# A change to a kernel

A Trainium2 kernel in raw Bass. Each change is traced through the code before it is run; then its result is given, and at the end why.

## The inputs

The reference program's inputs, by name, type and shape:

~~~text
dense_ctx: float32 [512, 16]
ids: int32 [512, 27]
tbl_0: float32 [1250, 128]
tbl_1: float32 [1000, 128]
tbl_2: float32 [12500, 128]
tbl_3: float32 [1250, 128]
tbl_4: float32 [125000, 128]
tbl_5: float32 [1000, 128]
tbl_6: float32 [12500, 128]
tbl_7: float32 [1000, 128]
tbl_8: float32 [1000, 128]
tbl_9: float32 [1250, 128]
tbl_10: float32 [1000, 128]
tbl_11: float32 [12500, 128]
tbl_12: float32 [12500, 128]
tbl_13: float32 [12500, 128]
tbl_14: float32 [12500, 128]
tbl_15: float32 [1250, 128]
tbl_16: float32 [1000, 128]
tbl_17: float32 [1000, 128]
tbl_18: float32 [1250, 128]
tbl_19: float32 [12500, 128]
tbl_20: float32 [12500, 128]
tbl_21: float32 [1250, 128]
tbl_22: float32 [1250, 128]
tbl_23: float32 [1250, 128]
tbl_24: float32 [1250, 128]
tbl_25: float32 [1000, 128]
tbl_26: float32 [1250, 128]
W_top1: float32 [367, 512]
b_top1: float32 [512]
W_top2: float32 [512, 256]
b_top2: float32 [256]
W_top3: float32 [256, 1]
~~~

## The kernel

This version passes the check below. Lines that stand in the diff are not repeated here, as marked.

~~~python
from contextlib import ExitStack
import concourse.bass as bass
import concourse.mybir as mybir
import numpy as np
FP32 = mybir.dt.float32
FP32R = mybir.dt.float32r
INT32 = mybir.dt.int32
ALU = mybir.AluOpType
ACT = mybir.ActivationFunctionType
P = 128
BATCH = 512
DIM = 128
ROWS = [1250, 1000, 12500, 1250, 125000, 1000, 12500, 1000, 1000, 1250, 1000, 12500, 12500, 12500,
        12500, 1250, 1000, 1000, 1250, 12500, 12500, 1250, 1250, 1250, 1250, 1000, 1250]
NF = len(ROWS)
DENSE = 16
# ... lines 17 to 23 stand in the diff
CHUNKS = [ROWS[f] // CHUNK for f in SELECTED]
MAX_CHUNKS = max(CHUNKS)
FIRST_CHUNK = [sum(CHUNKS[:k]) for k in range(NS + 1)]
FIRST_ONEHOT = [FIRST_CHUNK[k] - k for k in range(NS + 1)]
CHUNK_OF = [FIRST_CHUNK[k] + c for k in range(NS) for c in range(CHUNKS[k] - 1)]
SIZES = sorted(set(CHUNKS))
PER_BANK = 4
LOOKUP_GROUPS = [list(range(g, min(g + PER_BANK, NL))) for g in range(0, NL, PER_BANK)]
# ... lines 32 to 77 stand in the diff
    def add(*steps):
        for step in steps:
            if step[0] == "gram" and step[2] == 0:
                while lookups and lookups[0][1] <= step[1]:
                    order.append(lookups.pop(0))
            order.append(step)
    def add_lookups():
        order.append(lookups.pop(0))
    for k in range(NS):
        add(("select", k))
# ... lines 88 to 102 stand in the diff
def tower(nc, dense, ids, ids_rows, tables, w1, b1, w2, b2, w3, out):
# ... lines 104 to 139 stand in the diff
        ids_in = sem("ids_in")
        gathered = [[sem(f"gathered_{t}_{g}") for g in range(NG)] for t in range(TILES)]
        table_in = [sem(f"table_in_{r}") for r in range(RAW_RING)]
        ids_all_in = [sem(f"ids_all_in_{r}") for r in range(IDS_RING)]
        w_in = sem("w_in")
        dense_in = [sem(f"dense_in_{t}") for t in range(2)]
# ... lines 146 to 151 stand in the diff
        negated = sem("negated")
        onehot_done = sem("onehot_done")
        distance_done = sem("distance_done")
        last_done = sem("last_done")
        chunk_used = sem("chunk_used")
        transposed = sem("transposed")
        lookups_read = sem("lookups_read")
        selected_read = sem("selected_read")
# ... lines 160 to 165 stand in the diff
        featsT_done = sem("featsT_done")
        l1_full = sem("l1_full")
        h1_done = sem("h1_done")
        l2_full = sem("l2_full")
        h2_done = sem("h2_done")
# ... lines 171 to 181 stand in the diff
            def load_selected(k):
                f, n = SELECTED[k], CHUNKS[k]
                if k >= IDS_RING:
                    sp.wait_ge(onehot_done, FIRST_ONEHOT[k - IDS_RING + 1])
                    sp.wait_ge(distance_done, k - IDS_RING + 1)
                sp.dma_start(ids_all[:, k % IDS_RING, :],
                             ids_rows[f:f + 1, :].broadcast_to([CHUNK, BATCH])).then_inc(ids_all_in[k % IDS_RING], 16)
# ... lines 189 to 204 stand in the diff
                if t >= 2:
                    sp.wait_ge(featsT_full, t - 1)
                sp.dma_start(feats[:, t % 2, NPAIRS:FEATURES], dense[t * P:(t + 1) * P, :]).then_inc(dense_in[t % 2], 16)
            load_dense(0)
# ... lines 209 to 214 stand in the diff
            sp.dma_start(out.rearrange("n o -> o n"), y_sb[:, :]).then_inc(out_done, 16)
            sp.wait_ge(out_done, 16)
        @block.gpsimd
        def _(pool):
            for n, chunks in enumerate(SIZES):
# ... lines 220 to 239 stand in the diff
                n, r = CHUNKS[k], k % TABLE_RING
# ... lines 241 to 256 stand in the diff
            for k in range(BY_SCALAR):
                f, n = SELECTED[k], CHUNKS[k]
                act.dma_start(raw[:, k, 0:n * DIM], tables[f].rearrange("(p c) d -> p (c d)", c=n)).then_inc(table_in[k], 16)
# ... lines 260 to 274 stand in the diff
            for n, chunks in enumerate(SIZES):
                act.activation(minus_last[:, n:n + 1], number[:, n, chunks - 1:chunks], ACT.Copy,
                               scale=-1.0).then_inc(negated, 1)
            act.wait_ge(negated, len(SIZES))
            select_last(0)
            for step in SCHEDULE:
                if step[0] == "select":
                    if step[1] + 1 < NS:
                        select_last(step[1] + 1)
                    read_selected(step[1])
                    if step[1] + 2 < NS:
                        split_hi(step[1] + 2)
                elif step[0] == "transpose":
                    read_lookups(step[1], step[2])
                elif step[0] == "gram":
# ... lines 290 to 298 stand in the diff
                    act.wait_ge(w_in, 16 * 5)
                    if t:
                        act.wait_ge(l2_full, K3 * t)
                    for m in range(K2):
                        if m % 2 == 0:
                            act.wait_ge(l1_full, 2 * t + m // 2 + 1)
                        act.activation(h1T[:, m * P:(m + 1) * P], mlp[:, m // 2, (m % 2) * P:(m % 2 + 1) * P],
                                       ACT.Relu, bias=b1_sb[:, m:m + 1]).then_inc(h1_done, 1)
                elif step[0] == "layer2":
                    t = step[1]
                    if t:
                        act.wait_ge(l3_full, t)
                    for m in range(K3):
                        act.wait_ge(l2_full, K3 * t + m + 1)
                        act.activation(h2T[:, m * P:(m + 1) * P], mlp[:, m, 0:P], ACT.Relu,
                                       bias=b2_sb[:, m:m + 1]).then_inc(h2_done, 1)
        @block.vector
        def _(dve):
            dve.wait_ge(setup, SETUP)
            for n, chunks in enumerate(SIZES):
# ... lines 319 to 327 stand in the diff
                for c in range(CHUNKS[k] - 1):
                    n = FIRST_ONEHOT[k] + c
                    if n >= ONEHOT_RING:
                        dve.wait_ge(chunk_used, CHUNK_OF[n - ONEHOT_RING] + 1)
# ... lines 332 to 339 stand in the diff
                    if step[1] == 0:
# ... lines 341 to 374 stand in the diff
                    dve.wait_ge(featsT_full, t + 1)
                    if t:
                        dve.wait_ge(l1_full, 2 * t)
                    dve.tensor_copy(featsT[:, :], mlp[:, 0, 0:K1 * P]).then_inc(featsT_done, 1)
                elif step[0] == "layer3":
                    t = step[1]
                    dve.wait_ge(l3_full, t + 1)
                    dve.tensor_copy(y_sb[:, t * P:(t + 1) * P], mlp[0:1, 0, 0:P]).then_inc(y_done, 1)
        @block.tensor
        def _(pe):
            pe.wait_ge(setup, SETUP)
            def keep_busy(times):
                for _ in range(times):
                    pe.matmul(mlp[:, 1, 0:P], identity[:, :], identity[:, :], start=True, stop=True)
            keep_busy(WARM_UP)
            for step in SCHEDULE:
                kind, t = step[0], step[1]
                if kind == "select":
# ... lines 393 to 402 stand in the diff
                            return onehot_last[:, k % 2, :]
# ... lines 404 to 448 stand in the diff
                        pe.wait_ge(y_done, t)
# ... lines 450 to 456 stand in the diff
                        keep_busy(KEEP_BUSY)
                elif kind == "layer1":
                    pe.wait_ge(w_in, 16 * 5)
                    pe.wait_ge(featsT_done, t + 1)
                    for m in range(K2):
                        for k in range(K1):
                            last = pe.matmul(mlp[:, m // 2, (m % 2) * P:(m % 2 + 1) * P], w1_sb[:, k, m * P:(m + 1) * P],
                                             featsT[:, k * P:(k + 1) * P], start=(k == 0), stop=(k == K1 - 1))
                        if m % 2:
                            last.then_inc(l1_full, 1)
                elif kind == "layer2":
                    for m in range(K3):
                        for k in range(K2):
                            pe.wait_ge(h1_done, K2 * t + max(k + 1, 2))
                            last = pe.matmul(mlp[:, m, 0:P], w2_sb[:, k, m * P:(m + 1) * P],
                                             h1T[:, k * P:(k + 1) * P], start=(k == 0), stop=(k == K2 - 1))
                        last.then_inc(l2_full, 1)
                elif kind == "layer3":
                    for k in range(K3):
                        pe.wait_ge(h2_done, K3 * t + k + 1)
                        last = pe.matmul(mlp[0:1, 0, 0:P], w3_sb[:, k:k + 1], h2T[:, k * P:(k + 1) * P],
                                         start=(k == 0), stop=(k == K3 - 1))
                    last.then_inc(l3_full, 1)
def kernel(**inputs):
    import concourse.bacc as bacc
    from concourse.bass_utils import run_bass_kernel_spmd
    def columns(v):
        return np.ascontiguousarray(np.asarray(v).reshape(-1, P).T)
    w1 = np.asarray(inputs["W_top1"])
    w1_rows = np.zeros((K1 * P, H1), w1.dtype)
    w1_rows[:FEATURES] = w1[feature_rows()]
    ids = np.ascontiguousarray(inputs["ids"])
    arrays = {
        "in_dense": np.ascontiguousarray(inputs["dense_ctx"]),
        "in_ids": np.ascontiguousarray(ids.reshape(TILES, P, NF).transpose(1, 0, 2)),
        "in_ids_rows": np.ascontiguousarray(ids.T),
        **{f"in_tbl_{f}": np.ascontiguousarray(inputs[f"tbl_{f}"]) for f in range(NF)},
        "in_w1": w1_rows,
        "in_b1": columns(inputs["b_top1"]),
        "in_w2": np.ascontiguousarray(inputs["W_top2"]),
        "in_b2": columns(inputs["b_top2"]),
        "in_w3": columns(inputs["W_top3"]),
    }
    nc = bacc.Bacc("TRN2", target_bir_lowering=False, num_devices=1)
    dram = {name: nc.dram_tensor(name, a.shape, mybir.dt.from_np(a.dtype), kind="ExternalInput").ap()
            for name, a in arrays.items()}
    y = nc.dram_tensor("out_y", (BATCH, 1), FP32, kind="ExternalOutput").ap()
    tower(nc, dram["in_dense"], dram["in_ids"], dram["in_ids_rows"], [dram[f"in_tbl_{f}"] for f in range(NF)],
          dram["in_w1"], dram["in_b1"], dram["in_w2"], dram["in_b2"], dram["in_w3"], y)
    return run_bass_kernel_spmd(nc, [arrays], core_ids=[0]).results[0]["out_y"]
~~~

## The check

Each version is built for the chip and then run in the instruction-level simulator with its race detector on. The run must end, and the outputs must be finite and agree with the reference within bounds. A version can fail by a data race, a semaphore race, a deadlock, NaN or inf, wrong values, a read of memory that it has not written, or a refusal by the build. The simulator fills memory that was never written with NaN and refuses most reads of bytes that still belong to an earlier tile.

## Change 1, to the kernel above

~~~diff
--- before.py
+++ after.py
@@ -17,7 +17,7 @@
 H1, H2 = 512, 256
 TILES = BATCH // P
 CHUNK = 125
-SELECTED = sorted(sorted(range(NF), key=lambda f: (ROWS[f], f))[:9], key=lambda f: (ROWS[f], f))
+SELECTED = sorted(sorted(range(NF), key=lambda f: (ROWS[f], f))[:10], key=lambda f: (ROWS[f], f))
 LOOKED_UP = [f for f in range(NF) if f not in SELECTED]
 SLOTS = LOOKED_UP + SELECTED
 NS, NL = len(SELECTED), len(LOOKED_UP)
@@ -32,46 +32,67 @@
 NG = len(LOOKUP_GROUPS)
 QUAD = 32
 SIDE = P // QUAD
-USED = (SIDE - 1) * QUAD + NF
 GROUPS = P // SIDE
-STEP_GROUPS = 8
+STEP_GROUPS = 4
 STEPS = GROUPS // STEP_GROUPS
+HALF_STEPS = STEPS // 2
 WIDTH = 4
 def pack_plan():
-    copies, pairs = [], []
+    steps, pairs = [], []
     blocks = range(1, NF, WIDTH)
     for b0 in blocks:
         rows = min(WIDTH, NF - b0)
-        copies.append((b0 * QUAD, QUAD, rows, b0))
+        steps.append(("rectangle", b0, rows, b0))
         pairs += [(a, b) for b in range(b0, b0 + rows) for a in range(b0)]
     for r in range(1, WIDTH):
         inner = [b0 for b0 in blocks if b0 + r < NF]
-        copies.append(((1 + r) * QUAD + 1, WIDTH * (QUAD + 1), len(inner), r))
+        steps.append(("triangles", r, len(inner), r))
         pairs += [(b0 + x, b0 + r) for b0 in inner for x in range(r)]
-    return copies, pairs
-COPIES, PAIRS = pack_plan()
+    return steps, pairs
+def pair_views(square, kind, at, count, width):
+    if kind == "rectangle":
+        ba = square[:, at * QUAD:(at + count) * QUAD].rearrange("p (r x) -> p r x", x=QUAD)
+        ab = square[:, 0:width * QUAD].rearrange("p (x r) -> p r x", r=QUAD)
+        return ba[:, :, 0:width], ab[:, at:at + count, :]
+    diagonal = WIDTH * (QUAD + 1)
+    first = (1 + at) * QUAD + 1
+    ba = square[:, first:first + diagonal * count].rearrange("p (i y) -> p i y", y=diagonal)
+    first = QUAD + 1 + at
+    ab = square[:, first:first + diagonal * count].rearrange("p (i y) -> p i y", y=diagonal)
+    ab = ab[:, :, 0:WIDTH * QUAD].rearrange("p i (x y) -> p i x y", y=QUAD)
+    return ba[:, :, 0:width], ab[:, :, 0:width, 0]
+PACKING, PAIRS = pack_plan()
 NPAIRS = NF * (NF - 1) // 2
 FEATURES = NPAIRS + DENSE
 K1 = -(-FEATURES // P)
 K2, K3 = H1 // P, H2 // P
-WRITTEN = [sum(count * width for _, _, count, width in COPIES[:n]) for n in range(len(COPIES) + 1)]
-COPIES_OF = [min(n for n, w in enumerate(WRITTEN) if w >= min((k + 1) * P, NPAIRS)) for k in range(K1)]
-ROOM = max(first + step * count for first, step, count, _ in COPIES)
+WRITTEN = [sum(count * width for *_, count, width in PACKING[:n]) for n in range(len(PACKING) + 1)]
+PACKED_BY = [min(n for n, w in enumerate(WRITTEN) if w >= min((k + 1) * P, NPAIRS)) for k in range(K1)]
+ROOM = WIDTH * (QUAD + 1) * -(-NF // WIDTH) + 2 * QUAD + 1
 WARM_UP = 10
 KEEP_BUSY = 4
 LATE = 1
-SPREAD = [1, 1, 1, 2]
-ONEHOT_RING = 10
+SPREAD = {0: [1] * 5 + [0] * 3, 1: [1] * 5 + [0] * 3, 2: [1] * 5 + [0] * 3, 3: [0] * 8}
+MLP_AT = {1: {4: ["features"], 5: ["layer1"], 6: ["layer2"], 7: ["layer3"]},
+          2: {4: ["features"], 5: ["layer1"], 6: ["layer2"], 7: ["layer3"]},
+          3: {-1: ["features", "layer1", "layer2", "layer3"]}}
+ACT_QUADS = [2] * 8
+ONEHOT_RING = 7
 RAW_RING = 3
 TABLE_RING = 2
 BY_SCALAR = 2
 IDS_RING = 3
+ROWS_RING = 7
 def feature_rows():
     at = []
     for a, b in PAIRS:
         i, j = sorted((SLOTS[a], SLOTS[b]))
         at.append(j * (j - 1) // 2 + i)
     return at + list(range(NPAIRS, FEATURES))
+def act_blocks(n):
+    return n // STEPS * sum(ACT_QUADS) + sum(ACT_QUADS[:n % STEPS])
+def dve_blocks(n):
+    return SIDE * n - act_blocks(n)
 def schedule():
     lookups = [("transpose", t, g) for t in range(TILES) for g in range(NG)]
     order = []
@@ -88,15 +109,14 @@
         if k >= LATE:
             add_lookups()
     for t in range(TILES):
+        during = MLP_AT.get(t, {})
+        add(*[(stage, t - 1) for stage in during.get(-1, [])])
         for c in range(STEPS):
             add(("gram", t, c))
-            for _ in range(SPREAD[c]):
+            for _ in range(SPREAD[t][c]):
                 if lookups and lookups[0][1] <= t + 1:
                     add_lookups()
-            if t == TILES - 1:
-                add(*[[("features", t - 1)], [("layer1", t - 1)], [], [("layer2", t - 1), ("layer3", t - 1)]][c])
-            elif t:
-                add(("features layer1 layer2 layer3".split()[c], t - 1))
+            add(*[(stage, t - 1) for stage in during.get(c, [])])
     add(*[(stage, TILES - 1) for stage in ("features", "layer1", "layer2", "layer3")])
     return order
 SCHEDULE = schedule()
@@ -104,36 +124,41 @@
     with ExitStack() as ctx:
         def sb(name, shape, dt=FP32):
             return ctx.enter_context(nc.sbuf_tensor(name, shape, dt))
+        selecting = ExitStack()
+        def sel(name, shape, dt=FP32):
+            return selecting.enter_context(nc.sbuf_tensor(name, shape, dt))
         def ps(name, shape):
             return ctx.enter_context(nc.psum_tensor(name, shape, FP32))
         def sem(name):
             return ctx.enter_context(nc.semaphore(name))
         ids_sb = sb("ids_sb", [P, TILES, NF], INT32)
-        rows_sb = sb("rows_sb", [P, TILES, NL, DIM])
-        ids_all = sb("ids_all", [CHUNK, IDS_RING, BATCH], INT32)
-        raw = sb("raw", [CHUNK, RAW_RING, MAX_CHUNKS * DIM])
-        hi = sb("hi", [CHUNK, TABLE_RING, MAX_CHUNKS * DIM], FP32R)
-        lo = sb("lo", [CHUNK, TABLE_RING, MAX_CHUNKS * DIM], FP32R)
-        onehot = sb("onehot", [CHUNK, ONEHOT_RING, BATCH], FP32R)
-        onehot_last = sb("onehot_last", [CHUNK, 2, BATCH], FP32R)
-        distance = sb("distance", [CHUNK, BATCH])
-        number_i = sb("number_i", [CHUNK, 2, MAX_CHUNKS], INT32)
-        number = sb("number", [CHUNK, 2, MAX_CHUNKS])
-        minus_last = sb("minus_last", [CHUNK, 2])
-        embT = sb("embT", [P, TILES, GROUPS, SIDE, QUAD])
+        rows_sb = sb("rows_sb", [P, ROWS_RING, PER_BANK, DIM])
+        embT = sb("embT", [P, TILES, GROUPS, 2, SIDE, QUAD], FP32R)
         identity = sb("identity", [P, P])
-        blocks = sb("blocks", [P, GROUPS, NF])
+        zero = sb("zero", [P, 1])
+        feats = sb("feats", [P, 2, K1 * P])
+        y_sb = sb("y_sb", [1, BATCH])
+        w3_sb = sb("w3_sb", [P, K3])
+        b1_sb = sb("b1_sb", [P, K2])
+        b2_sb = sb("b2_sb", [P, K3])
+        ids_all = sel("ids_all", [CHUNK, IDS_RING, BATCH], INT32)
+        raw = sel("raw", [CHUNK, RAW_RING, MAX_CHUNKS * DIM])
+        hi = sel("hi", [CHUNK, TABLE_RING, MAX_CHUNKS * DIM], FP32R)
+        lo = sel("lo", [CHUNK, TABLE_RING, MAX_CHUNKS * DIM], FP32R)
+        onehot = sel("onehot", [CHUNK, ONEHOT_RING, BATCH], FP32R)
+        onehot_last = sel("onehot_last", [CHUNK, 2, BATCH], FP32R)
+        number_i = sel("number_i", [CHUNK, 2, MAX_CHUNKS], INT32)
+        number = sel("number", [CHUNK, 2, MAX_CHUNKS])
+        minus_last = sel("minus_last", [CHUNK, 2])
+        selecting.close()
+        w1_sb = sb("w1_sb", [P, K1, H1])
+        w2_sb = sb("w2_sb", [P, K2, H2])
+        blocks = sb("blocks", [P, GROUPS, 2, NF])
+        sums = sb("sums", [P, GROUPS, NF])
         square = sb("square", [P, ROOM])
-        feats = sb("feats", [P, 2, K1 * P])
         featsT = sb("featsT", [P, K1 * P])
         h1T = sb("h1T", [P, K2 * P])
         h2T = sb("h2T", [P, K3 * P])
-        y_sb = sb("y_sb", [1, BATCH])
-        w1_sb = sb("w1_sb", [P, K1, H1])
-        w2_sb = sb("w2_sb", [P, K2, H2])
-        w3_sb = sb("w3_sb", [P, K3])
-        b1_sb = sb("b1_sb", [P, K2])
-        b2_sb = sb("b2_sb", [P, K3])
         rowsT = ps("rowsT", [P, 2, BATCH])
         gram = ps("gram", [P, 2, 2, BATCH])
         mlp = ps("mlp", [P, 2, BATCH])
@@ -146,6 +171,7 @@
         out_done = sem("out_done")
         setup = sem("setup")
         number_done = sem("number_done")
+        low_padded = sem("low_padded")
         pad_done = sem("pad_done")
         hi_done = sem("hi_done")
         lo_done = sem("lo_done")
@@ -160,6 +186,8 @@
         gram_full = sem("gram_full")
         blocks_act = sem("blocks_act")
         blocks_dve = sem("blocks_dve")
+        lookups_low = sem("lookups_low")
+        summed = sem("summed")
         square_done = sem("square_done")
         packed = sem("packed")
         featsT_full = sem("featsT_full")
@@ -171,11 +199,10 @@
         l3_full = sem("l3_full")
         y_done = sem("y_done")
         def block_in(n, q):
-            rows = gram[q * QUAD:min((q + 1) * QUAD, USED), n % 2, :, 0:4 * SIDE * NF]
-            return rows.rearrange("p b (g m) -> p b g m", g=4)[:, :, :, q * NF:(q + 1) * NF]
+            rows = gram[q * QUAD:(q + 1) * QUAD, n % 2, :, :].rearrange("p b (g m x) -> p (b g) m x", m=2, x=P)
+            return rows[:, :, :, q * QUAD:q * QUAD + NF]
         def block_out(c, q):
-            rows = blocks[q * QUAD:min((q + 1) * QUAD, USED), c * STEP_GROUPS:(c + 1) * STEP_GROUPS, :]
-            return rows.rearrange("p (b g) f -> p b g f", b=2)
+            return blocks[q * QUAD:(q + 1) * QUAD, c * STEP_GROUPS:(c + 1) * STEP_GROUPS, :, :]
         block = ctx.enter_context(nc.Block())
         @block.sync
         def _(sp):
@@ -189,16 +216,14 @@
                 if k < BY_SCALAR:
                     return
                 if k >= RAW_RING:
-                    sp.wait_ge(hi_done, k - RAW_RING + 1)
-                    sp.wait_ge(lo_done, k - RAW_RING + 1)
+                    sp.wait_ge(hi_done, 2 * (k - RAW_RING + 1))
+                    sp.wait_ge(lo_done, 2 * (k - RAW_RING + 1))
                 sp.dma_start(raw[:, k % RAW_RING, 0:n * DIM],
                              tables[f].rearrange("(p c) d -> p (c d)", c=n)).then_inc(table_in[k % RAW_RING], 16)
+            sp.dma_start(ids_sb[:, :, :], ids).then_inc(ids_in, 16)
             load_selected(0)
-            sp.dma_start(ids_sb[:, :, :], ids).then_inc(ids_in, 16)
             load_selected(1)
             load_selected(2)
-            sp.dma_start(w1_sb[:, :, :], w1.rearrange("(k p) n -> p k n", p=P)).then_inc(w_in, 16)
-            sp.dma_start(w2_sb[:, :, :], w2.rearrange("(k p) n -> p k n", p=P)).then_inc(w_in, 16)
             for dst, src in ((w3_sb, w3), (b1_sb, b1), (b2_sb, b2)):
                 sp.dma_start(dst[:, :], src).then_inc(w_in, 16)
             def load_dense(t):
@@ -209,6 +234,9 @@
             load_dense(1)
             for k in range(3, NS):
                 load_selected(k)
+            sp.wait_ge(chunk_used, FIRST_CHUNK[NS])
+            sp.dma_start(w1_sb[:, :, :], w1.rearrange("(k p) n -> p k n", p=P)).then_inc(w_in, 16)
+            sp.dma_start(w2_sb[:, :, :], w2.rearrange("(k p) n -> p k n", p=P)).then_inc(w_in, 16)
             load_dense(2)
             load_dense(3)
             sp.wait_ge(y_done, TILES)
@@ -220,20 +248,26 @@
                 pool.iota(number_i[:, n, 0:chunks], pattern=[[1, chunks]], base=0,
                           channel_multiplier=chunks).then_inc(setup, 1)
             pool.memset(identity[:, :], 0.0).then_inc(setup, 1)
-            constants = len(SIZES) + 1
+            pool.memset(zero[:, :], 0.0).then_inc(setup, 1)
+            constants = len(SIZES) + 2
             pool.wait_ge(setup, constants)
             pool.affine_select(out=identity[:, :], in_=identity[:, :], compare_op=ALU.not_equal, fill=1.0,
                                base=0, pattern=[[-1, P]], channel_multiplier=1).then_inc(setup, 1)
             pool.wait_ge(ids_in, 16)
             for t in range(TILES):
                 for g, group in enumerate(LOOKUP_GROUPS):
-                    for n in group:
-                        f = LOOKED_UP[n]
+                    n = t * NG + g
+                    if n >= ROWS_RING:
+                        pool.wait_ge(transposed, n - ROWS_RING + 1)
+                    for x, slot in enumerate(group):
+                        f = LOOKED_UP[slot]
                         pool.indirect_dma_start(
-                            rows_sb[:, t, n, :], None, tables[f],
+                            rows_sb[:, n % ROWS_RING, x, :], None, tables[f],
                             bass.IndirectOffsetOnAxis(ap=ids_sb[:, t, f:f + 1], axis=0),
                         ).then_inc(gathered[t][g], 16)
-        SETUP = len(SIZES) + 2
+        SETUP = len(SIZES) + 3
+        def halves(width):
+            return (0, width // 2), (width // 2, width)
         @block.scalar
         def _(act):
             def split_hi(k):
@@ -241,16 +275,18 @@
                 act.wait_ge(table_in[k % RAW_RING], 16 * (k // RAW_RING + 1))
                 if k >= TABLE_RING:
                     act.wait_ge(chunk_used, FIRST_CHUNK[k - TABLE_RING + 1])
-                act.activation(hi[:, r, 0:n * DIM], raw[:, k % RAW_RING, 0:n * DIM], ACT.Copy).then_inc(hi_done, 1)
+                for first, last in halves(n * DIM):
+                    act.activation(hi[:, r, first:last], raw[:, k % RAW_RING, first:last], ACT.Copy).then_inc(hi_done, 1)
             def read_selected(k):
                 act.wait_ge(chunk_used, FIRST_CHUNK[k + 1])
-                act.activation(embT[:, :, :, :, NL + k].rearrange("p t g s -> p t s g"),
-                               mlp[:, k % 2, :].rearrange("p (t s g) -> p t s g", t=TILES, s=SIDE),
-                               ACT.Copy).then_inc(selected_read, 1)
+                for part in range(2):
+                    act.activation(embT[:, :, :, part, :, NL + k].rearrange("p t g s -> p t s g"),
+                                   gram[:, k % 2, part, :].rearrange("p (t s g) -> p t s g", t=TILES, s=SIDE),
+                                   ACT.Copy).then_inc(selected_read, 1)
             def read_lookups(t, g):
                 group = LOOKUP_GROUPS[g]
                 act.wait_ge(transposed, t * NG + g + 1)
-                act.activation(embT[:, t, :, :, group[0]:group[-1] + 1].rearrange("p g s f -> p f s g"),
+                act.activation(embT[:, t, :, 0, :, group[0]:group[-1] + 1].rearrange("p g s f -> p f s g"),
                                rowsT[:, (t * NG + g) % 2, 0:len(group) * P].rearrange(
                                    "p (f s g) -> p f s g", s=SIDE, g=GROUPS),
                                ACT.Copy).then_inc(lookups_read, 1)
@@ -260,15 +296,18 @@
             def select_last(k):
                 act.wait_ge(ids_all_in[k % IDS_RING], 16 * (k // IDS_RING + 1))
                 size = SIZES.index(CHUNKS[k])
-                if k:
-                    act.wait_ge(last_done, k)
-                act.activation(distance[:, :], ids_all[:, k % IDS_RING, :], ACT.Abs,
+                if k >= 2:
+                    act.wait_ge(chunk_used, FIRST_CHUNK[k - 1])
+                act.activation(onehot_last[:, k % 2, :], ids_all[:, k % IDS_RING, :], ACT.Abs,
                                bias=minus_last[:, size:size + 1]).then_inc(distance_done, 1)
                 act.wait_ge(distance_done, k + 1)
-                if k >= 2:
-                    act.wait_ge(chunk_used, FIRST_CHUNK[k - 1])
-                act.activation(onehot_last[:, k % 2, :], distance[:, :], ACT.Relu,
+                act.activation(onehot_last[:, k % 2, :], onehot_last[:, k % 2, :], ACT.Relu,
                                bias=1.0, scale=-1.0).then_inc(last_done, 1)
+            act.wait_ge(setup, SETUP)
+            for t in range(TILES):
+                pads = embT[:, t, :, 1, :, NF:QUAD]
+                act.activation(pads, zero[:, 0:1].unsqueeze(2).unsqueeze(3).broadcast_to([P, GROUPS, SIDE, QUAD - NF]),
+                               ACT.Copy).then_inc(low_padded, 1)
             split_hi(0)
             split_hi(1)
             act.wait_ge(number_done, len(SIZES))
@@ -290,9 +329,9 @@
                     _, t, c = step
                     n = t * STEPS + c
                     act.wait_ge(gram_full, n + 1)
-                    if t and c == 0:
-                        act.wait_ge(square_done, t)
-                    for q in range(SIDE // 2):
+                    if t and c % HALF_STEPS == 0:
+                        act.wait_ge(summed, 2 * (t - 1) + c // HALF_STEPS + 1)
+                    for q in range(ACT_QUADS[c]):
                         act.activation(block_out(c, q), block_in(n, q), ACT.Copy).then_inc(blocks_act, 1)
                 elif step[0] == "layer1":
                     t = step[1]
@@ -319,9 +358,10 @@
                 dve.tensor_copy(number[:, n, 0:chunks], number_i[:, n, 0:chunks]).then_inc(number_done, 1)
             def split_lo(k):
                 n, r = CHUNKS[k], k % TABLE_RING
-                dve.wait_ge(hi_done, k + 1)
-                dve.tensor_tensor(lo[:, r, 0:n * DIM], raw[:, k % RAW_RING, 0:n * DIM],
-                                  hi[:, r, 0:n * DIM], ALU.subtract).then_inc(lo_done, 1)
+                for h, (first, last) in enumerate(halves(n * DIM)):
+                    dve.wait_ge(hi_done, 2 * k + h + 1)
+                    dve.tensor_tensor(lo[:, r, first:last], raw[:, k % RAW_RING, first:last],
+                                      hi[:, r, first:last], ALU.subtract).then_inc(lo_done, 1)
             def select(k):
                 size = SIZES.index(CHUNKS[k])
                 dve.wait_ge(ids_all_in[k % IDS_RING], 16 * (k // IDS_RING + 1))
@@ -332,8 +372,9 @@
                     dve.tensor_scalar(onehot[:, n % ONEHOT_RING, :], ids_all[:, k % IDS_RING, :],
                                       number[:, size, c:c + 1], None, ALU.is_equal).then_inc(onehot_done, 1)
             dve.wait_ge(number_done, len(SIZES))
-            zeros = [blocks[P - QUAD:P, :, :], feats[:, :, FEATURES:K1 * P]]
-            zeros += [embT[:, t, :, :, NF:QUAD].rearrange("p g s f -> p (g s) f") for t in range(TILES)]
+            for t in range(TILES):
+                dve.memset(embT[:, t, :, 0, :, NF:QUAD].bitcast(FP32), 0.0).then_inc(pad_done, 1)
+            dve.memset(feats[:, :, FEATURES:K1 * P], 0.0).then_inc(pad_done, 1)
             for step in SCHEDULE:
                 if step[0] == "select":
                     select(step[1])
@@ -341,34 +382,49 @@
                         split_lo(0)
                     if step[1] + 1 < NS:
                         split_lo(step[1] + 1)
-                    if step[1] >= NS - len(zeros):
-                        dve.memset(zeros[step[1] - NS], 0.0).then_inc(pad_done, 1)
+                elif step[0] == "transpose":
+                    _, t, g = step
+                    n = t * NG + g
+                    slots = slice(LOOKUP_GROUPS[g][0], LOOKUP_GROUPS[g][-1] + 1)
+                    dve.wait_ge(lookups_read, n + 1)
+                    dve.tensor_tensor(embT[:, t, :, 1, :, slots].rearrange("p g s f -> p f s g"),
+                                      rowsT[:, n % 2, 0:len(LOOKUP_GROUPS[g]) * P].rearrange(
+                                          "p (f s g) -> p f s g", s=SIDE, g=GROUPS),
+                                      embT[:, t, :, 0, :, slots].rearrange("p g s f -> p f s g"),
+                                      ALU.subtract).then_inc(lookups_low, 1)
                 elif step[0] == "gram":
                     _, t, c = step
                     n = t * STEPS + c
-                    if n == 0:
-                        dve.wait_ge(pad_done, 2 + TILES)
                     dve.wait_ge(gram_full, n + 1)
-                    if t and c == 0:
+                    if t and c % HALF_STEPS == 0:
+                        dve.wait_ge(summed, 2 * (t - 1) + c // HALF_STEPS + 1)
+                    for q in range(ACT_QUADS[c], SIDE):
+                        dve.tensor_copy(block_out(c, q), block_in(n, q)).then_inc(blocks_dve, 1)
+                    if (c + 1) % HALF_STEPS:
+                        continue
+                    dve.wait_ge(blocks_act, act_blocks(n + 1))
+                    dve.wait_ge(blocks_dve, dve_blocks(n + 1))
+                    if t:
                         dve.wait_ge(square_done, t)
-                    for q in range(SIDE // 2, SIDE):
-                        dve.tensor_copy(block_out(c, q), block_in(n, q)).then_inc(blocks_dve, 1)
+                    half = slice((c + 1 - HALF_STEPS) * STEP_GROUPS, (c + 1) * STEP_GROUPS)
+                    dve.scalar_tensor_tensor(sums[:, half, :], blocks[:, half, 0, :], 0.5, blocks[:, half, 1, :],
+                                             ALU.mult, ALU.add).then_inc(summed, 1)
                     if c < STEPS - 1:
                         continue
-                    dve.wait_ge(blocks_act, 2 * STEPS * (t + 1))
-                    dve.wait_ge(blocks_dve, 2 * STEPS * (t + 1))
+                    dve.wait_ge(summed, 2 * (t + 1))
                     if t:
-                        dve.wait_ge(packed, len(COPIES) * t)
+                        dve.wait_ge(packed, len(PACKING) * t)
                     dve.transpose(square[:, 0:NF * QUAD].rearrange("p (j i) -> p j i", i=QUAD),
-                                  blocks[:, :, :].rearrange("p g j -> p j g")).then_inc(square_done, 1)
+                                  sums[:, :, :].rearrange("p g j -> p j g")).then_inc(square_done, 1)
                     dve.wait_ge(square_done, t + 1)
                     if t >= 2:
                         dve.wait_ge(featsT_full, t - 1)
                     at = 0
-                    for first, pitch, count, width in COPIES:
-                        src = square[:, first:first + pitch * count].rearrange("p (r x) -> p r x", x=pitch)
+                    for packing in PACKING:
+                        count, width = packing[2:]
                         dst = feats[:, t % 2, at:at + count * width].rearrange("p (r x) -> p r x", x=width)
-                        dve.tensor_copy(dst, src[:, :, 0:width]).then_inc(packed, 1)
+                        ba, ab = pair_views(square, *packing)
+                        dve.tensor_tensor(dst, ba, ab, ALU.add).then_inc(packed, 1)
                         at += count * width
                 elif step[0] == "features":
                     t = step[1]
@@ -393,10 +449,8 @@
                     k = t
                     r = k % TABLE_RING
                     n = CHUNKS[k]
-                    bank = mlp[:, k % 2, :]
                     if k >= 2:
-                        pe.wait_ge(selected_read, k - 1)
-                    pe.wait_ge(hi_done, k + 1)
+                        pe.wait_ge(selected_read, 2 * (k - 1))
                     def moving(c):
                         if c == n - 1:
                             pe.wait_ge(last_done, k + 1)
@@ -404,45 +458,46 @@
                         q = FIRST_ONEHOT[k] + c
                         pe.wait_ge(onehot_done, q + 1)
                         return onehot[:, q % ONEHOT_RING, :]
+                    def product(part, c, ones):
+                        pe.wait_ge((hi_done, lo_done)[part], 2 * k + 1 + c // (n // 2))
+                        return pe.matmul(gram[:, k % 2, part, :], (hi, lo)[part][:, r, c * DIM:(c + 1) * DIM],
+                                         ones, start=(c == 0), stop=(c == n - 1))
                     if k == 0:
                         for c in range(n):
-                            pe.matmul(bank, hi[:, r, c * DIM:(c + 1) * DIM], moving(c), start=(c == 0), stop=False)
-                        pe.wait_ge(lo_done, 1)
+                            product(0, c, moving(c))
                         for c in range(n):
-                            pe.matmul(bank, lo[:, r, c * DIM:(c + 1) * DIM], moving(c), start=False,
-                                      stop=(c == n - 1)).then_inc(chunk_used, 1)
+                            product(1, c, moving(c)).then_inc(chunk_used, 1)
                         continue
-                    pe.wait_ge(lo_done, k + 1)
                     for c in range(n):
                         ones = moving(c)
-                        pe.matmul(bank, hi[:, r, c * DIM:(c + 1) * DIM], ones, start=(c == 0), stop=False)
-                        pe.matmul(bank, lo[:, r, c * DIM:(c + 1) * DIM], ones, start=False,
-                                  stop=(c == n - 1)).then_inc(chunk_used, 1)
+                        product(0, c, ones)
+                        product(1, c, ones).then_inc(chunk_used, 1)
                 elif kind == "transpose":
                     g = step[2]
                     pe.wait_ge(gathered[t][g], 16 * len(LOOKUP_GROUPS[g]))
                     n = t * NG + g
                     if n >= 2:
                         pe.wait_ge(lookups_read, n - 1)
-                    for x, m in enumerate(LOOKUP_GROUPS[g]):
-                        last = pe.transpose(rowsT[:, n % 2, x * P:(x + 1) * P], rows_sb[:, t, m, :], identity[:, :])
+                        pe.wait_ge(lookups_low, n - 1)
+                    for x in range(len(LOOKUP_GROUPS[g])):
+                        last = pe.transpose(rowsT[:, n % 2, x * P:(x + 1) * P], rows_sb[:, n % ROWS_RING, x, :], identity[:, :])
                     last.then_inc(transposed, 1)
                 elif kind == "gram":
                     c = step[2]
                     n = t * STEPS + c
                     if c == 0:
-                        pe.wait_ge(pad_done, 2 + TILES)
-                        pe.wait_ge(selected_read, NS)
+                        pe.wait_ge(pad_done, TILES + 1)
+                        pe.wait_ge(low_padded, TILES)
+                        pe.wait_ge(selected_read, 2 * NS)
                         pe.wait_ge(lookups_read, NG * (t + 1))
+                        pe.wait_ge(lookups_low, NG * (t + 1))
                     if n >= 2:
-                        pe.wait_ge(blocks_act, 2 * (n - 1))
-                        pe.wait_ge(blocks_dve, 2 * (n - 1))
+                        pe.wait_ge(blocks_act, act_blocks(n - 1))
+                        pe.wait_ge(blocks_dve, dve_blocks(n - 1))
                     for g in range(STEP_GROUPS):
-                        first = c * STEP_GROUPS + g
-                        padded = embT[:, t, first, :, :].rearrange("p s f -> p (s f)")[:, 0:USED]
-                        four = embT[:, t, first, :, 0:NF]
-                        last = pe.matmul(gram[0:USED, n % 2, g // 4, (g % 4) * SIDE * NF:(g % 4 + 1) * SIDE * NF],
-                                         padded, four, start=True, stop=True)
+                        both = embT[:, t, c * STEP_GROUPS + g].rearrange("p m s f -> p (m s f)")
+                        last = pe.matmul(gram[:, n % 2, g // 2, (g % 2) * 2 * P:(g % 2 + 1) * 2 * P],
+                                         both[:, 0:P], both, start=True, stop=True)
                     last.then_inc(gram_full, 1)
                 elif kind == "features":
                     if t:
@@ -450,7 +505,7 @@
                     for k in range(K1):
                         if k == K1 - 1:
                             pe.wait_ge(dense_in[t % 2], 16 * (t // 2 + 1))
-                        pe.wait_ge(packed, len(COPIES) * t + COPIES_OF[k])
+                        pe.wait_ge(packed, len(PACKING) * t + PACKED_BY[k])
                         last = pe.transpose(mlp[:, 0, k * P:(k + 1) * P], feats[:, t % 2, k * P:(k + 1) * P], identity[:, :])
                     last.then_inc(featsT_full, 1)
                     if t == TILES - 1:
~~~

### Trace

1. Hunks, in order.
 - `SELECTED` takes 10 tables instead of 9.
 - `USED` goes, `STEP_GROUPS` becomes 4, and packing becomes `pair_views`. New constants are `SPREAD`, `MLP_AT`, `ACT_QUADS`, `ROWS_RING = 7` and `ONEHOT_RING = 7`.
 - The schedule loop uses these tables.
 - SBUF: `embT` becomes FP32R with hi and lo parts. `zero` and `sums` appear, `distance` goes, and a `selecting` stack is closed before `w1_sb`, `blocks` and others are allocated.
 - New semaphores are `low_padded`, `lookups_low` and `summed`. `block_in`/`block_out` gain the hi/lo axis.
 - SP: w1 and w2 load after `chunk_used`. Pool: `zero`, and a ring on `rows_sb`.
 - ACT: split halves, two reads per table, in-place `onehot_last`, pads.
 - DVE: memsets, low parts, half sums, pair additions.
 - PE: selection in `gram`, and FP32R gram products of 256 columns.

2. Constants. There are eight tables of 1000 rows, so the ten selected are those plus two of 1250. `CHUNKS` is 8 eight times, then 10 twice; `SIZES = [8, 10]`, NS = 10, NL = 17, NG = 5 (4, 4, 4, 4, 1). STEPS = 8 and HALF_STEPS = 4.

3. SBUF bytes per partition, permanent: `ids_sb` 432, `rows_sb` 7·4·128·4 = 14336, `embT` 4·32·2·4·32·4 = 131072, `identity` 512, `zero` 4, `feats` 3072, `y_sb` 2048, w3/b1/b2 32. Sum 151508. Selection: `ids_all` 6144, `raw` 15360, `hi` and `lo` 20480, `onehot` 14336, `onehot_last` 4096, small 168. Sum 60584. Total 212092 against about 208 KiB = 212992, as the Trainium skill's SBUF page gives it after the descriptor scratch. At most 900 bytes remain, and rounding the few small tensors to 32 bytes costs little over 100. The later set is 6144+4096+6912+3456+3956+1536+2048+1024 = 29172, inside the freed region. It fits narrowly.

4. The later set lies over `ids_all`, `raw` and part of `hi`. Is any old reader still live? SP loads w1 after `sp.wait_ge(chunk_used, FIRST_CHUNK[NS])`. Every last product waited for `last_done`, `onehot_done`, `hi_done` and `lo_done`, which follow the ACT and DVE reads of ids and raw. `blocks` is written after `gram_full`, behind `selected_read` 20, which ACT raises after all `chunk_used`. `sums`, `square`, `featsT`, `h1T` and `h2T` come later still. Ordered.

5. Onehot ring of 7. Table 0 does all hi products before any lo product, so `chunk_used` stays 0 meanwhile. Does DVE stall? It writes n = 0..6, seven entries, without a wait, then runs `split_lo(0)` and `split_lo(1)`. The eighth operand is `onehot_last`. No stall. Table 1, n = 7 waits for `chunk_used` 1, and lo is already written. Table 8 has nine entries; its eighth waits for its own first chunk, whose hi and lo were prepared at step 7. No cycle.

6. Split halves. `halves(1024)` cuts at 512, chunk 4; `halves(1280)` at 640, chunk 5. `2 * k + 1 + c // (n // 2)` gives 2k+1, then 2k+2, matching the increments. `raw` reuse at k = 3 waits for `hi_done` 2 and `lo_done` 2: both halves of table 0. `split_hi(2)` waits `chunk_used` 8, so hi and lo slot 0 are free.

7. In-place `onehot_last`: Abs to slot k%2 waits from k = 2 for `FIRST_CHUNK[k - 1]`, the end of table k-2. Relu waits for `distance_done` k+1. Rounding a distance to FP32R leaves 0 and values of at least 1 on the right side of Relu(1-d). One-hot stays exact.

8. Selection PSUM. Table k writes `gram[:, k % 2, part, :]`, with one accumulation group per bank, so interleaved hi and lo groups do not clear each other's bits. Table 2 waits for `selected_read` 2: both parts of table 0. `gram` 4, `rowsT` 2 and `mlp` 2 make eight banks.

9. Lookups. ACT writes hi, DVE waits `lookups_read` n+1, then subtracts with one PSUM input and one SBUF input. PE reuses the bank after both counts reach n-1, covering step n-2. `rows_sb`: gather 7 waits `transposed` 1. Selection takes nine lookup steps (k = 1..9), so tile 0's five are done, and tile 1's last comes in gram 0. Tiles 2 and 3 get five each in tiles 1 and 2. DVE's wait at a transpose depends on ACT's earlier `read_selected(k)` and `split_hi(k+2)`, fed by SP loads needing only earlier steps. No cycle appears.

10. Padding. Columns 27..31 of part 0 come from four DVE memsets, of part 1 from four ACT copies of `zero`, after `act.wait_ge(setup, SETUP)`. Setup counts 2 iotas, 2 memsets, 1 select = 5 = `len(SIZES) + 3`. PE waits `pad_done` 5 (four plus feats) and `low_padded` 4. All 256 operand columns have a writer: slots 0..16 lookups, 17..26 selected. The hi memset writes through `.bitcast(FP32)` into bytes an FP32R matmul reads. Could the builder refuse a producer not typed FP32R? The Trainium skill does not say; zero is exact either way. Left as a residual risk.

11. Gram. Each product is 256 columns, two per bank, four groups over two banks. `block_in` splits each bank into g = 2, m = 2, x = 128 and takes 27 columns from q·32, matching `blocks` [32, 4, 2, 27]. ACT reads quadrants 0 and 1, DVE 2 and 3; the Trainium skill's PSUM page says different quadrants of one bank do not collide. PE at n waits `act_blocks(n-1)` = 2(n-1), the release of step n-2. Good.

12. Half sums. At c = 3 DVE waits for `blocks_act` 2·4 and `blocks_dve` 8 in tile 0, then sums groups 0..15; at c = 7 groups 16..31. Tile 1, c = 0 waits `summed` 1 and c = 4 waits 2, so `blocks` halves are free. `sums` is rewritten after `square_done` t. The transpose waits for `summed` 2(t+1). Ordered.

13. Values: S[a,b] = 0.5·h_a·h_b + h_a·l_b; S[a,b]+S[b,a] gives h·h plus both cross terms, dropping only l·l. Rectangle b0 = 25: rows 25, 26 against columns 0..24 both ways, agreeing with `PAIRS`. Triangles r = 1: seven blocks, slice end 65+924 = 989 = `ROOM`, last element read 857, below the 864 written. `ab` at r = 3 peaks at 36+660+64 = 760. No unwritten column is read.

14. MLP order. Tiles 0 and 1 run after grams 4..7 of the next tile, tile 2 before gram (3,0), tile 3 at the end. `packed` for tile t precedes all of these on DVE. w1, w2 plus three small loads give `w_in` 80, and SP issues them before `load_dense(2)`, which waits on `featsT_full` 1. No cycle.

15. Weighing. No race, deadlock or wrong index emerged. The riskiest new access is w1/w2 and `blocks` over freed selection memory, closed by `sp.wait_ge(chunk_used, FIRST_CHUNK[NS])` and `pe.wait_ge(selected_read, 2 * NS)`. What remains is builder refusal over the bitcast memset or the narrow margin. A pass is expected.

Verdict before the run: it passes the check (chance of passing: 80 in 100).

### Result

The version passed the check.

## Why change 1 passed

A near version failed with a data race:

~~~text
RaceCondition: Single-core race (core 0)
WRITE(raw) without proper synchronization with prior op READ(raw) which is DVE instruction #16, but this WRITE is only synchronized with DVE instructions through #15. The current op is SDMA packets on HWDGE queue of SP (qSPDynamicHW) engines 0,1,2,3,4 (#11 on engine 0).
Prior Instruction I-685 : DVE TensorTensor wait:S[hi_done]>=2 out=[dt.float32r@lo_set+512:[[2560, 125], [1, 512]]] in=[dt.float32@raw_set+512:[[3840, 125], [1, 512]], dt.float32r@hi_set+512:[[2560, 125], [1, 512]]] op=AluOpType.subtract  update:S[lo_done]++1
[cut]
~~~

From that version to this one:

~~~diff
--- before.py
+++ after.py
@@ -217,6 +217,6 @@
                     return
                 if k >= RAW_RING:
-                    sp.wait_ge(hi_done, k - RAW_RING + 1)
-                    sp.wait_ge(lo_done, k - RAW_RING + 1)
+                    sp.wait_ge(hi_done, 2 * (k - RAW_RING + 1))
+                    sp.wait_ge(lo_done, 2 * (k - RAW_RING + 1))
                 sp.dma_start(raw[:, k % RAW_RING, 0:n * DIM],
                              tables[f].rearrange("(p c) d -> p (c d)", c=n)).then_inc(table_in[k % RAW_RING], 16)
~~~

The place most easily broken is reuse of the `raw` ring. `split_hi` and `split_lo` now run over two halves and each raises its semaphore per half, so a finished table is worth two counts. The code's own arithmetic decides it: the waits before the load must cover every reader of the old slot.

For k = 3 the load overwrites slot 0, last read for table 0. `sp.wait_ge(hi_done, 2 * (k - RAW_RING + 1))` and the same line on `lo_done` ask for 2, so both halves have been read. For k = 9 they ask for 14, covering tables 0 to 6, and table 6 is the previous user of slot 0.

The near version kept `k - RAW_RING + 1`. At k = 3 that is 1, met by the first half alone. Its message fits: I-685 is a DVE subtract reading `raw_set+512`, waiting `hi_done` >= 2 and raising `lo_done`, which is the second half of table 0. The SP write was ordered only through DVE #15, and this reader is #16. That the write is the k = 3 load is likely; the message does not print k.

Reuse of freed selection memory by w1 and w2 is held by `sp.wait_ge(chunk_used, FIRST_CHUNK[NS])`. Chip behaviour was not run.

The trace in hindsight. The forecast was right. Step 6 decided it: it counted two increments per table and matched `hi_done` 2 and `lo_done` 2 at k = 3, the very lines in which the near version differs. Step 15 ranks the freed memory as riskiest instead, though the near run broke at the raw ring.

Step 1 calls `SPREAD` and `ONEHOT_RING` new constants; both stood in the version before, with other values. Step 5 has table 8's hi and lo both prepared at step 7; DVE runs `split_lo(8)` there, but ACT runs `split_hi(8)` at step 6, which leaves the conclusion intact. Step 3 has one false number: "costs little over 100". Under the 32-byte rounding it assumes, the small tensors add 164 bytes (108 permanent, 56 selection), still within what is left; the rounding itself was a guess. The result settles that doubt, and step 10's doubt about the bitcast memset: this build accepted both.

To carry over. When one instruction that raises a semaphore is split into several, recount every wait on that semaphore, including the buffer-reuse waits on other queues, so that each still covers the last part that reads the old data.
